# A change to a kernel

A Trainium2 kernel in raw Bass. Each change is traced through the code before it is run; then its result is given, and at the end why.

## The inputs

The reference program's inputs, by name, type and shape:

~~~text
x: float32 [625, 1024]
src: int32 [20000]
dst: int32 [20000]
edge_type_8: int32 [20000]
L0_gnn_W: float32 [1024, 1024]
L0_gnn_a: float32 [1, 2048]
L1_gnn_weight: float32 [8, 1024, 1024]
L1_gnn_root: float32 [1024, 1024]
L1_gnn_bias: float32 [1024]
L1_gnn_w_gate: float32 [2048, 1024]
L1_gnn_b_gate: float32 [1024]
~~~

## The kernel

This version passes the check below. Parts that the changes do not touch are left out, as marked.

~~~python
import concourse.bass as bass
from concourse import mybir
from contextlib import ExitStack
def gat_rgcn_kernel(nc, dst_cols, src_cols, type_cols, dst_units, xT, x, weights, a, bias, b_gate, counts_dram, out):
    f32 = mybir.dt.float32
    f32r = mybir.dt.float32r
    bf16 = mybir.dt.bfloat16
    f16 = mybir.dt.float16
    i32 = mybir.dt.int32
    i16 = mybir.dt.int16
    ALU = mybir.AluOpType
    ACT = mybir.ActivationFunctionType
    X = mybir.AxisListType.X
    ds = bass.ds
    N, D = x.shape
    P = 128
    KT = D // P
    NT = -(-N // P)
    NP = NT * P
    H2 = D // 2
    R = counts_dram.shape[0]
    EPS = 1e-5
    SLOPE = 0.1
    FLT_MAX = 3.4028234e38
    TILES = dst_cols.shape[1]
    BODY = 5
    ALL_TILES = -(-TILES // BODY) * BODY
    STARTS = ALL_TILES - BODY + 1
    LOOP_END = STARTS * (ALL_TILES // BODY)
    SUB = 2
    UNITS = dst_units.shape[0]
    WIN = P // R
    WINDOWS = NP // WIN
    PER = P // WIN
    CODES = NT * R
    SPLIT = NP // 2
    NE = N + N % 2
    NCOL = [(0, 320), (320, NE - 320)]
    PART_S = (NT + 1) // 2
    RING = 4
    RING_A = 3
    STEPS = R + 1
    ITEMS = 1 + 2 * KT
    GB = 3
    SUMS = 2 * KT
    def rows(t):
        return P if t < NT - 1 else N - P * (NT - 1)
    C_dram = nc.dram_tensor("C_dram", (R, NT, P, NP), f32, kind="Internal").ap()
    edges_dram = nc.dram_tensor("edges_dram", (2, NP), f32, kind="Internal").ap()
    ctx = ExitStack()
    with ctx:
        def sem(name):
            return ctx.enter_context(nc.semaphore(name))
        def sb(name, shape, dt, where=ctx):
            return where.enter_context(nc.sbuf_tensor(name, shape, dt))
        M_hi = [sb("M_hi0", [P, KT, NP], f32r)]
        M_lo = [sb("M_lo0", [P, KT, NP], f32r)]
        w_ring = sb("w_raw", [P, RING, H2], f32)
        w_raw = [w_ring[:, b, :] for b in range(RING)]
# ... lines 60 to 71 left out
        h_sum = sb("h_sum", [P, NT, 2], f32)
        h_sq = sb("h_sq", [P, NT], f32)
        h_neg_mean = sb("h_neg_mean", [P, NT], f32)
        y_sum = sb("y_sum", [P, NT], f32)
        y_sq = sb("y_sq", [P, NT], f32)
        neg_mean = sb("neg_mean", [P, NT], f32)
        dots = sb("dots", [P, 4 * NT], f32)
        root_of = dots[:, 0:2]
        root_part = dots[:, 2:4]
        root_bits = dots[:, 4:6].bitcast(i32)
        spare_col = dots[:, 6:8]
        key = sb("key", [P, ALL_TILES], f32)
        table = sb("table", [P, NP], f16)
        ident = ident_r[:, :].bitcast(f32)
        ones = ones_r[:, :].bitcast(f32)
        pick = pick_r[:, :].bitcast(f32)
        with ExitStack() as first:
            xT_raw = sb("xT_raw", [P, KT, N], f32, first)
            iota_i = sb("iota_i", [P, NP], i32, first)
            h_raw = sb("h_raw", [P, NT, H2], f32, first)
        M1 = sb("M1", [P, 2, KT, NP], f32r)
        M_lo.append(M1[:, 0, :, :])
        M_hi.append(M1[:, 1, :, :])
        h_parts = M1[:, :, :, :].rearrange("p s a b -> p s (a b)").rearrange("p s (l t n) -> p (s l) t n", l=2, t=NT)
        def h_part(low, half, t, p=P):
            return h_parts[0:p, 2 * half + low, t, :]
        with ExitStack() as early:
            oh_s = sb("oh_s", [P, ALL_TILES * P], bf16, early)
            Cst = [None, sb("Cst1", [P, NT, R, P], f32r, early)]
            Cst[0] = sb("Cst0", [P, NT, R, P], f32r, early)
            lohi_row = sb("lohi_row", [1, WINDOWS], i32, early)
            zeros = sb("zeros", [P, P], bf16, early)
# ... lines 104 to 110 left out
                part_col = sb("part_col", [P, 1], f32, setup)
                win_edge = sb("win_edge", [P, 2], f32, setup)
# ... lines 113 to 121 left out
            hot = sb("hot", [P, BODY * NP], bf16, early)
# ... lines 123 to 131 left out
                col_sum = sb("col_sum", [P, NP], f32, agg)
                col_parts = sb("col_parts", [P, 2, NP], f32r, agg)
                x1_lo = sb("x1_lo", [P, NT, D], f32r, agg)
            with ExitStack() as elu:
                gt = [sb(f"gt{b}", [P, D], f32, elu) for b in range(2)]
                et = [sb(f"et{b}", [P, D], f32, elu) for b in range(2)]
            xf = sb("xf", [P, NT, D], f32, late)
            last_raw = [sb(f"last_raw{k}", [P, H2], f32, late) for k in range(KT)]
            space2 = sb("space2", [P, NT * D - KT * H2], f32, late)
            u = sb("u", [P, NT, D], f32, late)
            z = sb("z", [P, NT, D], f32, late)
            x1_hi = sb("x1_hi", [P, NT, D], f32r, late)
        hots_in = [hot[:, :], w_ring[:, :, :].rearrange("p b n -> p (b n)").bitcast(bf16)[:, 0:BODY * NP]]
        def one_hot(w, s, c0=0, c=NP):
            return hots_in[w % 2][:, s * NP + c0:s * NP + c0 + c]
        edge_rows = table[0:2, :].bitcast(f32)
        g_parts = [m[:, :, :].rearrange("p a b -> p (a b)") for m in (M_hi[0], M_lo[0])]
        def last_w(low, k):
            return g_parts[low][:, k * H2:(k + 1) * H2]
        ps = ctx.enter_context(nc.psum_tensor("ps", [P, 8 * H2], f32))
        def bank(b, p=P, c0=0, c=H2):
            return ps[0:p, b * H2 + c0:b * H2 + c0 + c]
        def pair(b, p=P):
            return ps[0:p, 2 * b * H2:2 * (b + 1) * H2]
        def xw_bank(t):
            return t if t < NT - 1 else 7
        SUM_BANK = 7
        SUM_COLS = [(0, PART_S * P), (PART_S * P, NP)]
        sum_rows = al_bc[0:2, 0:PART_S * P]
        def turn_bank(j, part):
            return 6 if (j, part) == (NT - 1, 1) else 4
        def turn_blocks(part):
            return (0, PART_S) if part == 0 else (PART_S, NT)
        def hp_pair(t):
            return (0, 1, 2, 3, 2)[t]
        def x1T_pair(t):
            return (1, 0, 1, 3, 2)[t]
# ... lines 169 to 180 left out
        pool_consts = sem("pool_consts")
# ... lines 182 to 192 left out
        window_copied = sem("window_copied")
# ... lines 194 to 254 left out
        SEG_Z = 2
        SEG_U = 4
        SEG_G = SEG_U + 2 * STEPS
        def chunk_rows(n, k):
            block = n // 2 if n < SEG_Z else STEPS + 2 if n < SEG_U else n // 2 - 1
            return block * D + k * P, (n % 2) * H2
        def used_before(n):
            return n * (KT - 1)
        def filled(n):
            return n * NT + NT
        def last_bank(t):
            return 5 + t if t < GB else t - GB
        Q = H2 // 2
        AHEAD = 5
        SPREAD = 8
        DOTS_AHEAD = 7
        WARM = 7
        TILEWISE = [(k, t) for t in range(NT) for k in range(AHEAD, KT)]
        def items(w):
            return TILEWISE[len(TILEWISE) * w // SPREAD:len(TILEWISE) * (w + 1) // SPREAD] if w < SPREAD else []
        def tile_w(t):
            return [w for w in range(SPREAD) if (KT - 1, t) in items(w)][0]
        DRAINS = [(t, piece) for t in range(NT) for piece in range(3)]
        DRAIN_FROM = tile_w(0) + 1
        def drains(w):
            n = 2 * (w - DRAIN_FROM) - 1
            return DRAINS[max(n, 0):max(n + 2, 0)]
        AL_W = DRAIN_FROM + len(DRAINS) // 2 + 1
        E_W, MULT_W = [], []
# ... lines 284 to 286 left out
        def hp_w(j):
            return MULT_W[j] + 3 if j < NT - 2 else WINDOWS
        TWINS = AL_W + 2
        def window_bank(w):
            return 2 if w >= TWINS and (WINDOWS - w) % 2 == 0 else 5
        def last_in_pair(w):
            return max([v for v in range(w) if window_bank(v) == window_bank(w)], default=-1)
        PE_ENGINE, DVE_ENGINE = mybir.EngineType.PE, mybir.EngineType.DVE
        def window_range(engine, w):
            why = "a start and a count of passes over the edge list, worked out above"
            return nc.values_load(lohi_row[0:1, w:w + 1], engines=(engine,), min_val=0, max_val=LOOP_END - 1,
                                  skip_runtime_bounds_check_because=why)
        block = ctx.enter_context(nc.Block())
        @block.sync
        def _(sp):
            def load_chunk(n, k, at=None, first=False):
                if not first:
                    sp.wait_ge(w_lo_done, 8 * n + k - RING + 1)
                r0, c0 = at or chunk_rows(n, k)
                sp.dma_start(w_raw[k % RING][:, :], weights[ds(r0, P), c0:c0 + H2]).then_inc(raw_here[k % RING], 16)
            def load_ahead(n, last=False):
                for k in range(KT):
                    if k < KT - RING:
                        load_chunk(n, k + RING)
                    elif not last:
                        load_chunk(n + 1, k + RING - KT)
            def flush(j):
                sp.wait_ge(window_copied, PER * (j + 1) + 1)
                for m in range(NT):
                    sp.dma_start(C_dram[:, m, :, j * P:(j + 1) * P].rearrange("r p n -> p r n"),
                                 Cst[j % 2][:, m, :, :].bitcast(f32)).then_inc(flushed[j], 16)
            def load_counts(i):
                sp.dma_start(C_hi[:, :, :].bitcast(f32), C_dram[ds(i, 1), :, :, :].rearrange("o m p n -> p (o m) n"))\
                  .then_inc(c_here, 16)
            for k in range(KT):
                load_chunk(0, k, first=k < RING)
                if k > 0:
                    sp.dma_start(xT_raw[:, k, :], xT[k * P:(k + 1) * P, :]).then_inc(xT_here[k], 16)
                if k == RING - 1:
                    sp.dma_start(units_i[:, :], dst_units).then_inc(edges_here, 16)
# ... lines 327 to 338 left out
            for t in range(NT):
                even = P if t < NT - 1 else rows(t) // 16 * 16
                sp.dma_start(u[0:even, t, :], x[t * P:t * P + even, :]).then_inc(x_here[t], 16)
                if even < rows(t):
                    sp.dma_start(u[even:rows(t), t, :], x[t * P + even:N, :]).then_inc(x_here[t], 16)
            sp.wait_ge(window_copied, WINDOWS + 1)
            for k in range(RING):
                load_chunk(SEG_Z, k)
# ... lines 347 to 365 left out
            def step_loads(i, odd, last):
                for h in range(2):
# ... lines 368 to 370 left out
                    if h == 1:
                        sp.wait_ge(edges_read, i + 1)
                        sp.dma_start(edges_dram[1 - odd, :].rearrange("(b n) -> b n", b=2), edge_rows).then_inc(edges_stored, 16)
                    for k in range(RING):
                        load_chunk(n + 1, k, at=((i + 1 + h) * D + k * P, (1 - h) * H2))
# ... lines 376 to 390 left out
            for k in range(KT):
                r0, c0 = chunk_rows(SEG_G + 1, k)
                sp.dma_start(last_raw[k][:, :], weights[ds(r0, P), c0:c0 + H2]).then_inc(last_here[k], 16)
                if k % 2 == 1:
                    load_chunk(SEG_G, RING + k // 2)
            for t in range(NT - 1):
                sp.wait_ge(y2_done, t + 1)
                sp.dma_start(out[t * P:(t + 1) * P, :], u[:, t, :]).then_inc(out_done, 16)
            even = rows(NT - 1) // 16 * 16
            for half in range(2):
                c = slice(half * H2, (half + 1) * H2)
                sp.wait_ge(y2_done, NT + half)
                sp.dma_start(out[P * (NT - 1):P * (NT - 1) + even, c], u[0:even, NT - 1, c]).then_inc(out_done, 16)
            sp.wait_ge(out_done, 16 * (NT + 3))
        @block.gpsimd
        def _(pool):
            pool.iota(iota_i[:, :], pattern=[[1, CODES], [P // 2, WIN]], base=0, channel_multiplier=0).then_inc(pool_consts, 1)
            pool.iota(part_col[:, :], pattern=[[0, 1]], base=0, channel_multiplier=1,
                      allow_small_or_imprecise_dtypes=True).then_inc(pool_consts, 1)
            pool.iota(iota_s[:, :], pattern=[[1, P]], base=0, channel_multiplier=0,
                      allow_small_or_imprecise_dtypes=True).then_inc(pool_consts, 1)
            pool.iota(iota_up[:, :, :], pattern=[[1, SUB], [SUB, UNITS]], base=1, channel_multiplier=0,
                      allow_small_or_imprecise_dtypes=True).then_inc(pool_consts, 1)
            pool.iota(iota_down[:, :, :], pattern=[[-1, SUB], [-SUB, UNITS]], base=1000, channel_multiplier=0,
                      allow_small_or_imprecise_dtypes=True).then_inc(pool_consts, 1)
            pool.iota(iota_body[:, :], pattern=[[BODY, ALL_TILES // BODY]], base=0, channel_multiplier=0,
                      allow_small_or_imprecise_dtypes=True).then_inc(pool_consts, 1)
            def split_chunk(n, k):
                pool.wait_ge(w_hi_done, 8 * n + k + 1)
                pool.tensor_tensor(w_lo[k % RING][:, :], w_raw[k % RING][:, :], w_hi[k % RING][:, :].bitcast(f32),
                                   ALU.subtract).then_inc(w_lo_done, 1)
            def last_chunk(k):
                pool.wait_ge(last_hi_done, k + 1)
                pool.tensor_tensor(last_w(1, k), last_raw[k][:, :], last_w(0, k).bitcast(f32),
                                   ALU.subtract).then_inc(last_lo_done, 1)
            def split_ahead(n, last=False):
                for k in range(KT):
                    if k < KT - RING:
                        split_chunk(n, k + RING)
                    elif not last:
                        split_chunk(n + 1, k + RING - KT)
            pool.wait_ge(window_counted, WINDOWS)
            for k in range(RING):
                split_chunk(SEG_Z, k)
            def x1_low(t):
                pool.wait_ge(x1_hi_done, t + 1)
                pool.tensor_tensor(x1_lo[0:rows(t), t, :], u[0:rows(t), t, :], x1_hi[0:rows(t), t, :].bitcast(f32),
                                   ALU.subtract).then_inc(x1_lo_done, 1)
# ... lines 439 to 455 left out
            split_ahead(SEG_U + 2 * R)
            pool.wait_ge(g_drained, ITEMS + ITEMS * R)
            for k in range(KT):
                split_chunk(SEG_U + 2 * R + 1 + (k + RING) // KT, (k + RING) % KT)
# ... lines 460 to 475 left out
        def _(act):
            act.dma_start(xT_raw[:, 0, :], xT[0:P, :]).then_inc(xT_here[0], 16)
            act.sem_inc(window_copied, 1)
            def split_chunk(n, k, first=False):
                act.wait_ge(raw_here[k % RING], 32 * n + 16 * (k // RING) + 16)
                if not first:
                    m, j = (n, k - RING) if k >= RING else (n - 1, k + KT - RING)
                    if j == KT - 1:
                        act.wait_ge(u_ready, filled(m))
                    else:
                        act.wait_ge(w_used, used_before(m) + j + 1)
                nc.scalar.copy(w_hi[k % RING][:, :], w_raw[k % RING][:, :]).then_inc(w_hi_done, 1)
            def split_ahead(n, last=False):
                for k in range(KT):
                    if k < KT - RING:
                        split_chunk(n, k + RING)
                    elif not last:
                        split_chunk(n + 1, k + RING - KT)
            for k in range(KT):
# ... lines 495 to 498 left out
                act.wait_ge(xT_here[k], 16)
                nc.scalar.copy(M_hi[0][:, k, 0:N], xT_raw[:, k, :]).then_inc(xT_hi_done, 1)
            for k in range(RING - 1):
                split_chunk(1, k)
            def copy_h(half, t):
                act.wait_ge(u_ready, NT * half + t + 1)
                if half == 1 and t > 0:
                    act.wait_ge(dot_done, 2 * t)
                nc.scalar.copy(h_part(0, half, t, rows(t)), bank(xw_bank(t), rows(t))).then_inc(h_hi_done, 1)
                if half == 0:
                    nc.scalar.copy(h_raw[0:rows(t), t, :], bank(xw_bank(t), rows(t))).then_inc(u_drained, 1)
            for t in range(NT):
                copy_h(0, t)
            for k in range(RING - 1, KT):
                split_chunk(1, k)
            def copy_window(w):
                j, v = divmod(w, PER)
                act.wait_ge(window_counted, w + 1)
                if v == 0 and j >= 2:
                    act.wait_ge(flushed[j - 2], 16 * NT)
                    act.wait_ge(turned, 2 * (j - 1))
                nc.scalar.copy(Cst[j % 2][:, :, :, v * WIN:(v + 1) * WIN].rearrange("p m r d -> p (m r) d")
                               .rearrange("p (b q) d -> p b q d", b=2),
                               ps[:, window_bank(w) * H2:(window_bank(w) + 2) * H2]
                               .rearrange("p (b n) -> p b n", b=2)[:, :, 0:SPLIT]
                               .rearrange("p b (q d) -> p b q d", d=WIN)).then_inc(window_copied, 1)
            def copy_summed(j, part):
                m0, m1 = turn_blocks(part)
                act.wait_ge(summed, 2 * j + part + 1)
                act.wait_ge(turned, 2 * j + part)
                nc.scalar.copy(all_r[:, 0:(m1 - m0) * P], bank(turn_bank(j, part), c=(m1 - m0) * P)).then_inc(summed_read, 1)
            def copy_turned(j, part):
                m0, m1 = turn_blocks(part)
                act.wait_ge(turned, 2 * j + part + 1)
                if j >= RING_A:
                    act.wait_ge(att_done, j - RING_A + 1)
                nc.scalar.copy(att16[:, j % RING_A, m0 * P:m1 * P], bank(turn_bank(j, part), c=(m1 - m0) * P)).then_inc(turned_read, 1)
            def add_ar(j):
                act.wait_ge(al_copied, 1)
                if j >= 2:
                    act.wait_ge(attT_lo_done, j - 1)
                nc.scalar.activation(tmp[j % 2][:, :], al_bc[:, :], ACT.Identity, bias=alr[:, NT + j:NT + j + 1])\
                  .then_inc(sum_done, 1)
            def exp_e(j):
                act.wait_ge(leaky_done, j + 1)
                nc.scalar.activation(tmp[j % 2][:, :], tmp[j % 2][:, :], ACT.Exp, scale=-1.0).then_inc(exp_done, 1)
            def att_high(j):
                act.wait_ge(att_done, j + 1)
                nc.scalar.copy(M_hi[0][:, j, :], tmp[j % 2][:, :]).then_inc(attT_hi_done, 1)
            for w in range(WINDOWS):
                copy_window(w)
# ... lines 550 to 558 left out
                if w == AL_W + 2:
                    act.wait_ge(al_ready, 1)
                    nc.scalar.copy(al_bc[:, :].rearrange("p (b n) -> p b n", b=2),
                                   pair(0).rearrange("p (b n) -> p b n", b=2)[:, :, 0:SPLIT]).then_inc(al_copied, 1)
                for j in range(NT):
                    if w == E_W[j]:
# ... lines 565 to 578 left out
            def exp_relu(t):
                act.wait_ge(hp_ready, t + 1)
                if t == 0:
                    act.wait_ge(rowsum_done, 1)
                if t >= 2:
                    act.wait_ge(y_done, t - 1)
                    act.wait_ge(y_sq_done, t - 1)
                s = rowsum[0:rows(t), t:t + 1]
                nc.scalar.activation(et[t % 2][0:rows(t), :], pair(hp_pair(t), rows(t)), ACT.Exp, scale=s).then_inc(elu_exp, 1)
                nc.scalar.activation(gt[t % 2][0:rows(t), :], pair(hp_pair(t), rows(t)), ACT.Relu, scale=s).then_inc(hp_read, 1)
            def square(t):
                r = slice(0, rows(t))
                act.wait_ge(y_done, t + 1)
                nc.scalar.activation(et[t % 2][r, :], u[r, t, :], ACT.Square, bias=neg_mean[r, t:t + 1],
                                     accum_out=y_sq[r, t:t + 1]).then_inc(y_sq_done, 1)
            act.wait_ge(eps_set, 1)
            def std(t0, t1):
                act.wait_ge(y_sq_done, t1)
                nc.scalar.activation(rstd[:, t0:t1], y_sq[:, t0:t1], ACT.Sqrt, bias=eps_col[:, :], scale=1.0 / D).then_inc(std_done, 1)
            def x1T_high(t):
                act.wait_ge(x1T_ready, t + 1)
                nc.scalar.copy(M_hi[0][:, :, t * P:t * P + rows(t)],
                               pair(x1T_pair(t)).rearrange("p (k n) -> p k n", k=KT)[:, :, 0:rows(t)]).then_inc(x1T_hi_done, 1)
# ... lines 602 to 619 left out
            def x1_high(t):
                nc.scalar.copy(x1_hi[0:rows(t), t, :], u[0:rows(t), t, :]).then_inc(x1_hi_done, 1)
            x1_high(0)
            split_chunk(SEG_Z, RING)
# ... lines 624 to 633 left out
            def sums_high(i, odd, half):
                for e in range(half * SUMS // 2, (half + 1) * SUMS // 2):
                    c0, cn = NCOL[e % 2]
                    act.wait_ge(g_ready, ITEMS * i + e + 2)
                    nc.scalar.copy(M_hi[1 - odd][:, e // 2, c0:c0 + cn], bank(5 + (e + 1) % GB, c=cn)).then_inc(sum_hi_done, 1)
            def step_work(i, odd):
                for half in range(2):
                    split_ahead(2 * i + SEG_U + half)
                    sums_high(i, odd, half)
# ... lines 643 to 645 left out
            def last_chunk(k):
                act.wait_ge(last_here[k], 16)
                if k == 0:
                    act.wait_ge(u_ready, filled(SEG_G - 1))
                nc.scalar.copy(last_w(0, k), last_raw[k][:, :]).then_inc(last_hi_done, 1)
            def tanh(t):
                nc.scalar.activation(u[0:rows(t), t, :], u[0:rows(t), t, :], ACT.Tanh).then_inc(tanh_done, 1)
            def turned_u(t, kh):
                act.wait_ge(uT_ready, kh * NT + t + 1)
                nc.scalar.copy(M_hi[1][:, 4 * kh:4 * kh + 4, t * P:t * P + rows(t)],
                               bank(5 + (kh * NT + t) % GB).rearrange("p (k n) -> p k n", k=4)[:, :, 0:rows(t)])\
                  .then_inc(uT_hi_done, 1)
# ... lines 658 to 705 left out
        def _(dve):
            steps = [0]
            def step(ins):
                steps[0] += 1
                ins.then_inc(dve_step, 1)
                dve.wait_ge(dve_step, steps[0])
# ... lines 712 to 714 left out
            dve.sem_inc(edges_back, 16)
            v.memset(ones, 1.0).then_inc(ones_set, 1)
            v.memset(pick[:, 0:3:2], 0.0)
            v.memset(pick[:, 1:2], 1.0)
            v.memset(zeros[:, :], 0.0)
            v.memset(eps_col[:, :], EPS).then_inc(eps_set, 1)
            v.memset(mv[:, :, :], 1.0)
            v.memset(scale[0][:, :], 1.0)
            v.memset(src_h[:, :, :], 0.0)
            v.memset(key[:, :], -1.0)
            v.memset(y_sq[:, :], 1.0)
            step(v.memset(dots[:, :], 0.0))
            dve.wait_ge(pool_consts, 6)
            v.tensor_scalar(table[:, :], iota_i[:, :], 1.0 / (P // 2), None, ALU.mult)
            v.tensor_scalar(ident_r[:, :], iota_s[:, :], part_col[:, :], None, ALU.is_equal)
            v.tensor_scalar(win_edge[:, 0:1], part_col[:, :], float(WIN), None, ALU.mult)
            step(v.tensor_scalar(win_edge[:, 1:2], part_col[:, :], float(WIN), float(WIN - 1), ALU.mult, ALU.add))
            def split_low(n, k):
                dve.wait_ge(w_hi_done, 8 * n + k + 1)
                v.tensor_tensor(w_lo[k % RING][:, :], w_raw[k % RING][:, :], w_hi[k % RING][:, :].bitcast(f32),
                                ALU.subtract).then_inc(w_lo_done, 1)
            def one_hots(c):
                t0, t1 = ALL_TILES * c // KT, ALL_TILES * (c + 1) // KT
                n = t1 - t0
                v.tensor_tensor(oh_s[:, t0 * P:t1 * P].rearrange("p (t a b) -> p t a b", a=P // 2, b=2),
                                iota_s[:, :].rearrange("p (a b) -> p a b", b=2).unsqueeze(1).broadcast_to([P, n, P // 2, 2]),
                                src_h[:, t0:t1, :].unsqueeze(2).broadcast_to([P, n, P // 2, 2]), ALU.is_equal).then_inc(oh_done, 1)
            def lows(k):
                dve.wait_ge(xT_hi_done, k + 1)
                v.tensor_tensor(M_lo[0][:, k, 0:N], xT_raw[:, k, :], M_hi[0][:, k, 0:N].bitcast(f32), ALU.subtract)\
                 .then_inc(xT_lo_done, 1)
                split_low(0, k)
            def unit_limits():
                dve.wait_ge(edges_here, 64)
                tiles_i = units_i[:, :].rearrange("u (s e) -> u s e", s=SUB)
                v.tensor_reduce(unit_mm[:, 0, :], tiles_i, X, ALU.max)
                step(v.tensor_reduce(unit_mm[:, 1, :], tiles_i, X, ALU.min))
                for c in range(2):
                    for h in range(SUB):
                        d = v.tensor_scalar(unit_diag[:, c, h, :], ident[0:UNITS, 0:UNITS], unit_mm[:, c, h:h + 1], None, ALU.mult)
                d.then_inc(units_diag_done, 1)
            def edge_keys():
                v.tensor_scalar(src_in[:, :], ints[:, 1, :], P - 1, None, ALU.bitwise_and)
                step(v.tensor_scalar(src_tile[:, :], ints[:, 1, :], 7, None, ALU.arith_shift_right))
                v.tensor_copy(src_h[:, 0:TILES, :], src_in[:, :].unsqueeze(2).broadcast_to([P, TILES, 2]))
                step(v.scalar_tensor_tensor(code_f[:, :], src_tile[:, :], float(R), ints[:, 2, :], ALU.mult, ALU.add))
                step(v.scalar_tensor_tensor(key[:, 0:TILES], code_f[:, :], 1.0 / (P // 2), ints[:, 0, :], ALU.mult, ALU.add))
# ... lines 762 to 798 left out
            dve.wait_ge(lohi_turned, 1)
            v.tensor_copy(lohi_row[:, :], ps[0:1, 6 * H2:6 * H2 + WINDOWS]).then_inc(row_done, 1)
            dve.wait_ge(row_done, 1)
            def low_h(t):
                r = slice(0, rows(t))
                dve.wait_ge(h_hi_done, t + 1)
                dve.wait_ge(u_drained, NT + t + 1)
                v.tensor_tensor(h_part(1, 0, t, rows(t)), h_raw[r, t, :], h_part(0, 0, t, rows(t)).bitcast(f32),
                                ALU.subtract).then_inc(h_lo_done, 1)
            def dot(half, lr, t, source, junk):
                r = slice(0, rows(t))
                at = (2 * half + lr) * NT + t
                v.scalar_tensor_tensor(junk[r, :], source, 1.0, a_bc[r, half * H2 + lr * D:half * H2 + lr * D + H2],
                                       ALU.mult, ALU.mult, accum_out=dots[r, at:at + 1]).then_inc(dot_done, 1)
            def dot_raw(n):
                t, lr = divmod(n, 2)
                if n > 0:
                    dve.wait_ge(dot_done, n)
                dot(0, lr, t, h_raw[0:rows(t), t, :], h_part(1, 1, NT - 1))
            def drain_h(t, piece):
                r = slice(0, rows(t))
                o = bank(xw_bank(t), rows(t))
                if piece < 2:
                    dve.wait_ge(h_hi_done, NT + t + 1)
                    dve.wait_ge(dot_done, 2 * NT + 2 * t)
                    dot(1, piece, t, o, M_lo[0][:, piece, 0:H2])
                else:
                    v.tensor_tensor(h_part(1, 1, t, rows(t)), o, h_part(0, 1, t, rows(t)).bitcast(f32),
                                    ALU.subtract).then_inc(u_drained, 1)
            def leaky(j):
                dve.wait_ge(sum_done, j + 1)
                v.scalar_tensor_tensor(tmp[j % 2][:, :], tmp[j % 2][:, :], SLOPE, tmp[j % 2][:, :], ALU.mult, ALU.max)\
                 .then_inc(leaky_done, 1)
            def att_mult(j):
                dve.wait_ge(exp_done, j + 1)
                dve.wait_ge(turned_read, 2 * j + 2)
                v.scalar_tensor_tensor(tmp[j % 2][:, :], tmp[j % 2][:, :], FLT_MAX, att16[:, j % RING_A, :], ALU.min, ALU.mult)\
                 .then_inc(att_done, 1)
            def att_low(j):
                dve.wait_ge(attT_hi_done, j + 1)
                v.tensor_tensor(M_lo[0][:, j, :], tmp[j % 2][:, :], M_hi[0][:, j, :].bitcast(f32), ALU.subtract)\
                 .then_inc(attT_lo_done, 1)
            dve.wait_ge(oh_done, KT)
            turns = [dve.alloc_register(f"dve_turn{g}") for g in range(2)]
            for turn in turns:
                dve.reg_mov(turn, 1)
            tile_at = dve.alloc_register("dve_tile_at")
            def hots(w):
                turn = turns[w % 2]
                n = dve.snap(turn, min_val=1, max_val=WINDOWS * ALL_TILES)
                tile = dve.snap(tile_at, min_val=0, max_val=ALL_TILES - BODY)
                for s in range(BODY):
                    dve.wait_ge(counted[w % 2][s], n)
                    v.tensor_scalar(one_hot(w, s), table[:, :], float(WIN * w),
                                    key[:, ds(tile + s, 1)], ALU.add, ALU.is_equal).then_inc(built[w % 2][s], 1)
                dve.reg_add(turn, turn, 1)
                dve.reg_add(tile_at, tile_at, BODY)
            for w in range(WINDOWS):
                first_pass = window_range(DVE_ENGINE, w)
                dve.reg_mod(tile_at, first_pass, STARTS)
                if w == 1:
                    dve.wait_ge(w_lo_done, 2 * KT)
                with dve.Fori(first_pass, LOOP_END, STARTS + BODY):
                    hots(w)
                if w == 0:
                    split_low(1, AHEAD)
# ... lines 865 to 897 left out
            dve.wait_ge(sums_ready, 1)
            v.tensor_scalar(rowsum[:, :], bank(SUM_BANK, c=NT), EPS, None, ALU.add).then_inc(sums_read, 1)
            dve.wait_ge(sums_read, 1)
            v.reciprocal(rowsum[:, :], rowsum[:, :]).then_inc(rowsum_done, 1)
            def add_elu(t):
                r = slice(0, rows(t))
                dve.wait_ge(x_here[t], 16 if t < NT - 1 else 32)
                dve.wait_ge(elu_exp, t + 1)
                dve.wait_ge(hp_read, t + 1)
                step(v.scalar_tensor_tensor(gt[t % 2][r, :], et[t % 2][r, :], 1.0, gt[t % 2][r, :], ALU.min, ALU.add))
                step(v.scalar_tensor_tensor(u[r, t, :], gt[t % 2][r, :], -1.0, u[r, t, :], ALU.add, ALU.add,
                                            accum_out=y_sum[r, t:t + 1]))
                v.tensor_scalar(neg_mean[r, t:t + 1], y_sum[r, t:t + 1], -1.0 / D, None, ALU.mult).then_inc(y_done, 1)
            def inverse_std(t0, t1):
                guess = rstd[:, t0:t1]
                dve.wait_ge(y_sq_done, t1)
                step(v.tensor_scalar(root_of, y_sq[:, t0:t1], 1.0 / D, EPS, ALU.mult, ALU.add))
                step(v.tensor_scalar(root_bits, root_of.bitcast(i32), 1, None, ALU.arith_shift_right))
                step(v.tensor_scalar(guess.bitcast(i32), root_bits, -1.0, 1597463007.0, ALU.mult, ALU.add))
                for _ in range(3):
                    step(v.tensor_tensor(root_part, root_of, guess, ALU.mult))
                    step(v.scalar_tensor_tensor(root_part, root_part, -0.5, guess, ALU.mult, ALU.mult))
                    step(v.scalar_tensor_tensor(guess, root_part, 1.5, guess, ALU.add, ALU.mult))
            def inverted_std(t0, t1, batch):
                dve.wait_ge(std_done, batch)
                step(v.reciprocal(rstd[:, t0:t1], rstd[:, t0:t1]))
            def normalize(t0, t1):
                for t in range(t0, t1):
                    r = slice(0, rows(t))
                    v.tensor_scalar(u[r, t, :], u[r, t, :], neg_mean[r, t:t + 1], rstd[r, t:t + 1], ALU.add, ALU.mult)\
                     .then_inc(x1_done, 1)
            def x1T_low(t):
                dve.wait_ge(x1T_hi_done, t + 1)
                v.tensor_tensor(M_lo[0][:, :, t * P:t * P + rows(t)],
                                pair(x1T_pair(t)).rearrange("p (k n) -> p k n", k=KT)[:, :, 0:rows(t)],
                                M_hi[0][:, :, t * P:t * P + rows(t)].bitcast(f32), ALU.subtract).then_inc(x1T_lo_done, 1)
# ... lines 934 to 956 left out
            def add_u(i, odd, half, t):
                r = slice(0, rows(t))
                if t == 0 and half == 0:
                    dve.wait_ge(edges_back, 16 * i + 16)
                    v.reciprocal(scale[odd][:, :], scale[odd][:, :]).then_inc(scale_ready, 1)
                    dve.wait_ge(scale_ready, i + 1)
                dve.wait_ge(u_ready, 2 * NT * i + NT * (SEG_U + half) + t + 1)
                v.scalar_tensor_tensor(u[r, t, half * H2:(half + 1) * H2], bank(t, rows(t)), scale[odd][r, t:t + 1],
                                       u[r, t, half * H2:(half + 1) * H2], ALU.mult, ALU.add).then_inc(u_drained, 1)
            def column_sums(i):
                dve.wait_ge(c_here, 16 * i + 16)
                v.tensor_reduce(col_sum[:, :], C_hi[:, :, :].bitcast(f32).rearrange("p m n -> p n m"), X, ALU.add)\
                 .then_inc(col_step, 1)
                dve.wait_ge(col_step, 3 * i + 1)
                v.tensor_copy(col_parts[:, 0, :], col_sum[:, :]).then_inc(col_step, 1)
                dve.wait_ge(col_step, 3 * i + 2)
                v.tensor_tensor(col_parts[:, 1, :], col_sum[:, :], col_parts[:, 0, :].bitcast(f32), ALU.subtract).then_inc(col_step, 1)
            def edge_counts(i):
                dve.wait_ge(g_ready, ITEMS * i + 1)
                v.tensor_scalar(edge_rows, bank(5, 2, c=SPLIT), 1.0, None, ALU.max).then_inc(g_drained, 1)
                dve.wait_ge(g_drained, ITEMS * (i + 1) + 1)
                dve.sem_inc(edges_read, 1)
            def sum_low(i, odd, e):
                c0, cn = NCOL[e % 2]
                dve.wait_ge(sum_hi_done, SUMS * i + e + 1)
                v.tensor_tensor(M_lo[1 - odd][:, e // 2, c0:c0 + cn], bank(5 + (e + 1) % GB, c=cn),
                                M_hi[1 - odd][:, e // 2, c0:c0 + cn].bitcast(f32), ALU.subtract).then_inc(g_drained, 1)
            def step_work(i, odd):
                for half in range(2):
                    if half == 0:
                        column_sums(i)
                    add_u(i, odd, half, 0)
                    if half == 0:
                        edge_counts(i)
                    for n in range(SUMS // 2):
                        sum_low(i, odd, half * SUMS // 2 + n)
                        if n < NT - 1:
                            add_u(i, odd, half, n + 1)
# ... lines 995 to 1007 left out
            def minus_x(t):
                r = slice(0, rows(t))
                dve.wait_ge(tanh_done, t + 1)
                dve.wait_ge(xf_done, t + 1)
                step(v.tensor_tensor(u[r, t, :], u[r, t, :], xf[r, t, :], ALU.subtract))
            def gated(o, r, t, c):
                step(v.tensor_tensor(o, o, z[r, t, c], ALU.add))
                step(v.tensor_tensor(o, o, u[r, t, c], ALU.mult))
            def gate(t, half, from_bank):
                r, c = slice(0, rows(t)), slice(half * H2, (half + 1) * H2)
                dve.wait_ge(u_ready, NT * (SEG_G + half) + t + 1)
                o = bank(from_bank, rows(t))
                gated(o, r, t, c)
                v.scalar_tensor_tensor(u[r, t, c], xf[r, t, c], 2.0, o, ALU.mult, ALU.add,
                                       accum_out=h_sum[r, t, half:half + 1]).then_inc(u_drained, 1)
                dve.wait_ge(u_drained, NT * (SEG_G + half) + t + 1 + NT)
            quarters = stats[:, 0:2, :, :].rearrange("p a b s -> p (a b) s")
            def gate_quarter(q, from_bank, from_col):
                t = NT - 1
                r, c = slice(0, rows(t)), slice(q * Q, (q + 1) * Q)
                at = NT * SEG_G + NT if q < 2 else NT * SEG_G + 2 * NT + q - 2
                dve.wait_ge(u_ready, at)
                o = bank(from_bank, rows(t), c0=from_col, c=Q)
                if q < 3:
# ... lines 1032 to 1037 left out
            def normalized(t, mean, op):
                r = slice(0, rows(t))
                dve.wait_ge(std2_done, t + 1)
                step(v.reciprocal(rstd[r, t:t + 1], rstd[r, t:t + 1]))
                v.tensor_scalar(u[r, t, :], u[r, t, :], mean, rstd[r, t:t + 1], op, ALU.mult).then_inc(y2_done, 1)
# ... lines 1043 to 1074 left out
        def _(pe):
            mm = nc.tensor.matmul
            for g in range(2):
                for s in range(BODY):
                    pe.sem_inc(counted[g][s], 1)
            def product_item(k, t, lhs_hi, lhs_lo, opens, closes_, to=None):
                c = slice(t * P, t * P + rows(t))
                o = bank(t if to is None else to, rows(t))
                mm(o, lhs_hi[:, k, c], w_hi[k % RING][:, :], start=opens, stop=False)
                mm(o, lhs_lo[:, k, c], w_hi[k % RING][:, :], start=False, stop=False)
                last = mm(o, lhs_hi[:, k, c], w_lo[k % RING][:, :], start=False, stop=closes_)
                if closes_:
                    last.then_inc(u_ready, 1)
                elif t == NT - 1:
                    last.then_inc(w_used, 1)
            def xw_item(half, k, t):
                if t == 0:
                    pe.wait_ge(w_lo_done, 8 * half + k + 1)
                    if half == 0:
                        pe.wait_ge(xT_lo_done, k + 1)
                if k == 0:
                    pe.wait_ge(u_drained, NT * half + t + 1)
                product_item(k, t, M_hi[0], M_lo[0], k == 0, k == KT - 1, to=xw_bank(t))
            def chunk_items(*ks):
                for k in ks:
                    for t in range(NT):
                        xw_item(0, k, t)
# ... lines 1102 to 1128 left out
                          unit_diag[:, c, :, :].rearrange("u s v -> u (s v)"), start=True, stop=True)
            last.then_inc(units_bcast, 1)
            chunk_items(4, 5, 6)
            pe.wait_ge(lohi_done, 1)
            mm(ps[0:1, 6 * H2:6 * H2 + WINDOWS], lohi[:, 7:8], ident[0:WINDOWS, 0:WINDOWS],
               start=True, stop=True).then_inc(lohi_turned, 1)
            chunk_items(7)
            for k in range(AHEAD):
                for t in range(NT):
                    xw_item(1, k, t)
            def sum_counts(j, part):
                m0, m1 = turn_blocks(part)
                pe.wait_ge(window_copied, PER * (j + 1) + 1)
                if turn_bank(j, part) == 4:
                    pe.wait_ge(turned_read, 2 * j + part)
                o = bank(turn_bank(j, part), c=(m1 - m0) * P).rearrange("p (m n) -> p m n", n=P)
                for r in range(R):
                    last = mm(o, ident_r[:, :], Cst[j % 2][:, m0:m1, r, :], start=r == 0, stop=r == R - 1)
                last.then_inc(summed, 1)
            def turn_sums(j, part):
                m0, m1 = turn_blocks(part)
                pe.wait_ge(summed_read, 2 * j + part + 1)
                for m in range(m1 - m0):
                    last = mm(bank(turn_bank(j, part), c0=m * P, c=P), all_r[:, m * P:(m + 1) * P], ident_r[:, :], start=True, stop=True)
                last.then_inc(turned, 1)
            def att_h(t, d, half):
                c, k = slice(t * P, t * P + rows(t)), slice(0, rows(d))
                o = bank(2 * hp_pair(t) + half, rows(t))
                mm(o, M_hi[0][k, d, c], h_parts[k, 2 * half, d, :], start=d == 0, stop=False)
                mm(o, M_lo[0][k, d, c], h_parts[k, 2 * half, d, :], start=False, stop=False)
                return mm(o, M_hi[0][k, d, c], h_parts[k, 2 * half + 1, d, :], start=False, stop=d == NT - 1)
            def row_sums(d):
                k = slice(0, rows(d))
                for m, att in enumerate((M_hi[0], M_lo[0])):
                    for b, (c0, c1) in enumerate(SUM_COLS):
                        last = mm(bank(SUM_BANK, 2, c=c1 - c0), pick_r[k, 1 - b:3 - b], att[k, d, c0:c1],
                                  start=d == 0 and m == 0 and b == 0, stop=d == NT - 1, skip_group_check=True)
                if d == NT - 1:
                    last.then_inc(sum_rows_ready, 1)
            def turn_row_sums():
                pe.wait_ge(sum_rows_read, 1)
                for t in range(NT):
                    b = 0 if t < PART_S else 1
                    c0 = t * P - SUM_COLS[b][0]
                    last = mm(bank(SUM_BANK, c0=t, c=1), sum_rows[:, c0:c0 + P], ident[0:2, b:b + 1], start=True, stop=True)
                last.then_inc(sums_ready, 1)
            pe.wait_ge(row_done, 1)
            pe.wait_ge(oh_done, KT)
            turns = [pe.alloc_register(f"pe_turn{g}") for g in range(2)]
            for turn in turns:
                pe.reg_mov(turn, 1)
            edge_at = pe.alloc_register("pe_edge_at")
            def counts(w):
                turn = turns[w % 2]
                n = pe.snap(turn, min_val=1, max_val=WINDOWS * ALL_TILES)
                edge = pe.snap(edge_at, min_val=0, max_val=(ALL_TILES - BODY) * P)
                for s in range(BODY):
                    pe.wait_ge(built[w % 2][s], n)
                    for c in range(2):
                        last = mm(bank(window_bank(w) + c, c=SPLIT), oh_s[:, ds(edge + s * P, P)],
                                  one_hot(w, s, c * SPLIT, SPLIT),
                                  start=False, stop=False, skip_group_check=True)
                    last.then_inc(counted[w % 2][s], 1)
                pe.reg_add(turn, turn, 1)
                pe.reg_add(edge_at, edge_at, BODY * P)
            for w in range(WINDOWS):
                first_pass = window_range(PE_ENGINE, w)
                pe.reg_mod(edge_at, first_pass, STARTS)
                pe.reg_mul(edge_at, edge_at, P)
                pe.wait_ge(window_copied, last_in_pair(w) + 2)
                if w == TWINS + (WINDOWS - TWINS) % 2:
                    pe.wait_ge(u_drained, 2 * NT + 4)
                for c in range(2):
# ... lines 1202 to 1228 left out
            def turn_x1(t):
                pe.wait_ge(x1_done, t + 1)
                for k in range(KT):
                    last = nc.tensor.transpose(pair(x1T_pair(t))[:, k * P:k * P + rows(t)], u[0:rows(t), t, k * P:(k + 1) * P],
                                               ident[0:rows(t), 0:rows(t)])
                last.then_inc(x1T_ready, 1)
            E = NT - 1
            pe.wait_ge(window_copied, WINDOWS)
            for half in range(2):
                att_h(1, 0, half)
# ... lines 1239 to 1255 left out
            for t in range(NT):
# ... lines 1257 to 1271 left out
                if t == 3:
                    pe.wait_ge(hp_read, 2)
                    turn_x1(0)
                    turn_x1(1)
            def product(n, lhs_hi, lhs_lo, before, open_=True, close=True, sums_before=None):
                for k in range(KT):
                    pe.wait_ge(w_lo_done, 8 * n + k + 1)
                    if sums_before is not None:
                        pe.wait_ge(g_drained, sums_before + 1 + 2 * (k + 1))
                    for t in range(NT):
                        if k == 0 and open_ and before is not None:
                            pe.wait_ge(u_drained, before + t + 1)
                        product_item(k, t, lhs_hi, lhs_lo, open_ and k == 0, close and k == KT - 1)
            def z_items(k, tiles):
                pe.wait_ge(w_lo_done, 8 * SEG_Z + k + 1)
                for t in tiles:
                    product_item(k, t, M_hi[0], M_lo[0], k == 0, k == KT - 1)
# ... lines 1289 to 1332 left out
            def step_work(i, odd):
                for half in range(2):
                    n = 2 * i + SEG_U + half
                    product(n, M_hi[odd], M_lo[odd], 2 * NT * i + NT * (SEG_U + half),
                            sums_before=ITEMS * i if half == 0 else None)
                    aggregate(i, half)
# ... lines 1339 to 1341 left out
            def turn_u(t, kh):
                it = kh * NT + t
                pe.wait_ge(u_drained, NT * (SEG_G - 2 + kh) + t + 1 + NT)
                if it >= GB:
                    pe.wait_ge(uT_lo_done, it - GB + 1)
                for k in range(4):
                    last = nc.tensor.transpose(bank(5 + it % GB, c0=k * P, c=rows(t)),
                                               u[0:rows(t), t, (4 * kh + k) * P:(4 * kh + k + 1) * P],
                                               ident[0:rows(t), 0:rows(t)])
                last.then_inc(uT_ready, 1)
# ... lines 1352 to 1382 left out
def kernel(**inputs):
# ... lines 1384 to 1393 left out
    def padded(v, fill):
        row = np.full((tiles * 128,), fill, np.int32)
        row[:edges] = v
        return row
# ... lines 1398 to 1413 left out
    args = [nc.dram_tensor(name, v.shape, mybir.dt.from_np(v.dtype), kind="ExternalInput").ap() for name, v in arrays.items()]
    counts = nc.dram_tensor("counts_dram", (relations, -(-n // 128), 128, 128 * -(-n // 128)), mybir.dt.int16, kind="Internal").ap()
    out = nc.dram_tensor("out", (n, d), mybir.dt.float32, kind="ExternalOutput").ap()
# ... lines 1417 to 1419 left out
~~~

## The check

Each version is built for the chip and then run in the instruction-level simulator with its race detector on. The run must end, and the outputs must be finite and agree with the reference within bounds. A version can fail by a data race, a semaphore race, a deadlock, NaN or inf, wrong values, a read of memory that it has not written, or a refusal by the build. The simulator fills memory that was never written with NaN and refuses most reads of bytes that still belong to an earlier tile.

## Change 1, to the kernel above

~~~diff
--- before.py
+++ after.py
@@ -30,10 +30,13 @@
     SUB = 2
     UNITS = dst_units.shape[0]
     WIN = P // R
-    WINDOWS = NP // WIN
+    WINDOWS = N // WIN
+    WIDE = WINDOWS - 2
     PER = P // WIN
     CODES = NT * R
     SPLIT = NP // 2
+    HOT = NP + CODES
+    assert N == WINDOWS * WIN + 1
     NE = N + N % 2
     NCOL = [(0, 320), (320, NE - 320)]
     PART_S = (NT + 1) // 2
@@ -43,6 +46,10 @@
     ITEMS = 1 + 2 * KT
     GB = 3
     SUMS = 2 * KT
+    def win_at(w):
+        return WIN * w + (w > WIDE)
+    def cols(w):
+        return HOT if w == WIDE else NP
     def rows(t):
         return P if t < NT - 1 else N - P * (NT - 1)
     C_dram = nc.dram_tensor("C_dram", (R, NT, P, NP), f32, kind="Internal").ap()
@@ -81,13 +88,13 @@
         root_bits = dots[:, 4:6].bitcast(i32)
         spare_col = dots[:, 6:8]
         key = sb("key", [P, ALL_TILES], f32)
-        table = sb("table", [P, NP], f16)
+        table = sb("table", [P, HOT], f16)
         ident = ident_r[:, :].bitcast(f32)
         ones = ones_r[:, :].bitcast(f32)
         pick = pick_r[:, :].bitcast(f32)
         with ExitStack() as first:
             xT_raw = sb("xT_raw", [P, KT, N], f32, first)
-            iota_i = sb("iota_i", [P, NP], i32, first)
+            iota_i = sb("iota_i", [P, HOT], i32, first)
             h_raw = sb("h_raw", [P, NT, H2], f32, first)
         M1 = sb("M1", [P, 2, KT, NP], f32r)
         M_lo.append(M1[:, 0, :, :])
@@ -141,10 +148,10 @@
             u = sb("u", [P, NT, D], f32, late)
             z = sb("z", [P, NT, D], f32, late)
             x1_hi = sb("x1_hi", [P, NT, D], f32r, late)
-        hots_in = [hot[:, :], w_ring[:, :, :].rearrange("p b n -> p (b n)").bitcast(bf16)[:, 0:BODY * NP]]
+        hots_in = [hot[:, :], w_ring[:, :, :].rearrange("p b n -> p (b n)").bitcast(bf16)[:, 0:BODY * HOT]]
         def one_hot(w, s, c0=0, c=NP):
-            return hots_in[w % 2][:, s * NP + c0:s * NP + c0 + c]
-        edge_rows = table[0:2, :].bitcast(f32)
+            return hots_in[w % 2][:, s * cols(w) + c0:s * cols(w) + c0 + c]
+        edge_rows = table[0:2, 0:NP].bitcast(f32)
         g_parts = [m[:, :, :].rearrange("p a b -> p (a b)") for m in (M_hi[0], M_lo[0])]
         def last_w(low, k):
             return g_parts[low][:, k * H2:(k + 1) * H2]
@@ -311,7 +318,7 @@
                     elif not last:
                         load_chunk(n + 1, k + RING - KT)
             def flush(j):
-                sp.wait_ge(window_copied, PER * (j + 1) + 1)
+                sp.wait_ge(window_copied, min(PER * (j + 1), WINDOWS) + 1)
                 for m in range(NT):
                     sp.dma_start(C_dram[:, m, :, j * P:(j + 1) * P].rearrange("r p n -> p r n"),
                                  Cst[j % 2][:, m, :, :].bitcast(f32)).then_inc(flushed[j], 16)
@@ -404,7 +411,8 @@
             sp.wait_ge(out_done, 16 * (NT + 3))
         @block.gpsimd
         def _(pool):
-            pool.iota(iota_i[:, :], pattern=[[1, CODES], [P // 2, WIN]], base=0, channel_multiplier=0).then_inc(pool_consts, 1)
+            pool.iota(iota_i[:, 0:NP], pattern=[[1, CODES], [P // 2, WIN]], base=0, channel_multiplier=0).then_inc(pool_consts, 1)
+            pool.iota(iota_i[:, NP:HOT], pattern=[[1, CODES]], base=WIN * (P // 2), channel_multiplier=0).then_inc(pool_consts, 1)
             pool.iota(part_col[:, :], pattern=[[0, 1]], base=0, channel_multiplier=1,
                       allow_small_or_imprecise_dtypes=True).then_inc(pool_consts, 1)
             pool.iota(iota_s[:, :], pattern=[[1, P]], base=0, channel_multiplier=0,
@@ -517,7 +525,11 @@
                 if v == 0 and j >= 2:
                     act.wait_ge(flushed[j - 2], 16 * NT)
                     act.wait_ge(turned, 2 * (j - 1))
-                nc.scalar.copy(Cst[j % 2][:, :, :, v * WIN:(v + 1) * WIN].rearrange("p m r d -> p (m r) d")
+                d0 = win_at(w) - j * P
+                if w == WIDE:
+                    nc.scalar.copy(Cst[j % 2][:, :, :, d0 + WIN].rearrange("p m r -> p (m r)"),
+                                   bank(window_bank(w) + 1, c0=SPLIT, c=CODES))
+                nc.scalar.copy(Cst[j % 2][:, :, :, d0:d0 + WIN].rearrange("p m r d -> p (m r) d")
                                .rearrange("p (b q) d -> p b q d", b=2),
                                ps[:, window_bank(w) * H2:(window_bank(w) + 2) * H2]
                                .rearrange("p (b n) -> p b n", b=2)[:, :, 0:SPLIT]
@@ -724,11 +736,13 @@
             v.memset(key[:, :], -1.0)
             v.memset(y_sq[:, :], 1.0)
             step(v.memset(dots[:, :], 0.0))
-            dve.wait_ge(pool_consts, 6)
+            dve.wait_ge(pool_consts, 7)
             v.tensor_scalar(table[:, :], iota_i[:, :], 1.0 / (P // 2), None, ALU.mult)
             v.tensor_scalar(ident_r[:, :], iota_s[:, :], part_col[:, :], None, ALU.is_equal)
-            v.tensor_scalar(win_edge[:, 0:1], part_col[:, :], float(WIN), None, ALU.mult)
-            step(v.tensor_scalar(win_edge[:, 1:2], part_col[:, :], float(WIN), float(WIN - 1), ALU.mult, ALU.add))
+            v.tensor_scalar(win_edge[:, 0:1], part_col[:, :], float(WIDE), None, ALU.is_gt)
+            step(v.tensor_scalar(win_edge[:, 1:2], part_col[:, :], float(WIDE), float(WIN - 1), ALU.is_ge, ALU.add))
+            for c in range(2):
+                step(v.scalar_tensor_tensor(win_edge[:, c:c + 1], part_col[:, :], float(WIN), win_edge[:, c:c + 1], ALU.mult, ALU.add))
             def split_low(n, k):
                 dve.wait_ge(w_hi_done, 8 * n + k + 1)
                 v.tensor_tensor(w_lo[k % RING][:, :], w_raw[k % RING][:, :], w_hi[k % RING][:, :].bitcast(f32),
@@ -849,7 +863,7 @@
                 tile = dve.snap(tile_at, min_val=0, max_val=ALL_TILES - BODY)
                 for s in range(BODY):
                     dve.wait_ge(counted[w % 2][s], n)
-                    v.tensor_scalar(one_hot(w, s), table[:, :], float(WIN * w),
+                    v.tensor_scalar(one_hot(w, s, c=cols(w)), table[:, 0:cols(w)], float(win_at(w)),
                                     key[:, ds(tile + s, 1)], ALU.add, ALU.is_equal).then_inc(built[w % 2][s], 1)
                 dve.reg_add(turn, turn, 1)
                 dve.reg_add(tile_at, tile_at, BODY)
@@ -1138,7 +1152,7 @@
                     xw_item(1, k, t)
             def sum_counts(j, part):
                 m0, m1 = turn_blocks(part)
-                pe.wait_ge(window_copied, PER * (j + 1) + 1)
+                pe.wait_ge(window_copied, min(PER * (j + 1), WINDOWS) + 1)
                 if turn_bank(j, part) == 4:
                     pe.wait_ge(turned_read, 2 * j + part)
                 o = bank(turn_bank(j, part), c=(m1 - m0) * P).rearrange("p (m n) -> p m n", n=P)
@@ -1185,8 +1199,9 @@
                 for s in range(BODY):
                     pe.wait_ge(built[w % 2][s], n)
                     for c in range(2):
-                        last = mm(bank(window_bank(w) + c, c=SPLIT), oh_s[:, ds(edge + s * P, P)],
-                                  one_hot(w, s, c * SPLIT, SPLIT),
+                        n_c = SPLIT if c == 0 else cols(w) - SPLIT
+                        last = mm(bank(window_bank(w) + c, c=n_c), oh_s[:, ds(edge + s * P, P)],
+                                  one_hot(w, s, c * SPLIT, n_c),
                                   start=False, stop=False, skip_group_check=True)
                     last.then_inc(counted[w % 2][s], 1)
                 pe.reg_add(turn, turn, 1)
~~~

### Trace

1. The diff by hunk.
 - Constants: `WINDOWS = N // WIN`, `WIDE = WINDOWS - 2`, `HOT = NP + CODES`, and an assert on N.
 - Helpers `win_at` and `cols`.
 - `table` and `iota_i` widen to HOT.
 - `hots_in[1]` is cut from `w_ring` at BODY * HOT. `one_hot` strides by `cols(w)`. `edge_rows` takes `table[0:2, 0:NP]`.
 - `flush` and `sum_counts` wait on `min(PER * (j + 1), WINDOWS) + 1`.
 - A seventh iota fills `iota_i[:, NP:HOT]`, and the DVE waits for `pool_consts` 7.
 - `copy_window` uses `d0` and adds an ACT copy for WIDE.
 - `win_edge` is computed with comparisons.
 - The DVE one-hot and the PE counts use the wider second half.

2. Sizes. `hp_pair` has five entries, so NT = 5 and NP = 640. `for k in range(4)` in `turn_u`, with `4 * kh + k`, gives KT = 8 and H2 = 512. N and R come from the shapes of `x` and `counts_dram`; here they are inferred. `copy_h(1, t)` waits only for `dot_done` 2t, which protects `h_raw` tiles up to t-1. Stack placement puts `h_raw` at 32N + 2560 under M1, and the half-1 high part starts at 20480. That wait matches N = 625 (`h_raw` at 22560). The assert with WIN = 16 and R = 8 then gives WINDOWS = 39, WIDE = 37, CODES = 40, HOT = 680.

3. Does `one_hot` fit for the wide window? Window 37 is odd, so it uses `hots_in[1]`. The ring holds 4 * 512 * 4 = 8192 bytes, or 4096 bf16, and 5 * 680 = 3400. The last slice is 2720..3400. `hot` itself keeps 3200 elements, which would be too small for an even WIDE. Under the inferred N that case does not arise.

4. Ring ownership. The old view already reached into `w_raw[3]` (6144 bytes on, ending at 6400) and now ends at 6800. Window 1 waits `w_lo_done` 2 * KT, so the subtractions of earlier chunks are complete. The SEG_Z loads wait `window_copied` WINDOWS + 1, meaning all 39 windows. No new overlap in time.

5. Table values. The first iota yields code + 64 * d at column code * 16 + d. The new one yields code + 1024. Times 1/64 this is 16 + code/64, at most 16 + 39/64. In fp16 the spacing in 16..32 is 1/64, so each is exact. At 32 odd codes would round, but WIN is 16. Adding `float(win_at(w))` = 592 matches key = dst + code/64 for dst = 608.

6. `pool_consts`: two iotas into `iota_i`, then part_col, iota_s, iota_up, iota_down and iota_body, seven increments. The wait of 7 covers all before `table` is computed.

7. Window edges. Column 0 first holds p > 37, column 1 holds (p >= 37) + 15. The `step` on the second waits for its completion, and the first stands ahead of it in the VectorE's strict FIFO. Then 16p is added, each under `step`. Window 36: 576..591. Window 37: 592..608. Window 38: 609..624. This equals `win_at` and covers N - 1 = 624.

8. PSUM width. `n_c` is 320 for c = 0 and 360 for c = 1, within 512. `window_bank(37)`: 39 - 37 = 2, even, so banks 2 and 3. The extras sit in bank 3, columns 320..359. Are they started cleanly? The matmuls use `start=False`, and the opener begins at the left-out lines after `for c in range(2):`. If it has `start=True` over 320 columns and 128 partitions, the Trainium skill on PSUM says the bits of the whole 2 KiB bank are cleared in those quadrants, so the first count overwrites the extra columns and later ones add. The opener is unseen, so this rests on its form. Window 37 must get at least one pass.

9. Copying. For w = 37, j = 4 and d0 = 592 - 512 = 80. The main copy fills 80..95 and the new copy fills column 96 for 5 * 8 = 40 pairs, merging strides 1024 and 128 legally. Window 38 has d0 = 97 and fills 97..112. Nothing overlaps or is skipped. Both ACT copies follow `window_counted` 38. The increment is on the second, and ScalarE is a strict FIFO, so `window_copied` covers both before PE may reuse banks 2 and 3.

10. Columns 113..127 of tile 4 are no longer rewritten. Do they hold NaN? `Cst[0]` was completely written for j = 0 and 2, so they hold tile 2's finite counts. In attention the turned sums put those destinations in partitions 113..127. `att_h` and `row_sums` read `slice(0, rows(d))`, with rows(4) = 113. In the steps, `NCOL` reaches NE = 626, one stale column, while products take `t * P + rows(t)`. The `scalar_tensor_tensor` in `add_u` reads scale only in `rows(t)`. `aggregate` is left out, but a stale destination column stays its own column. The stale data is finite and discarded.

11. Waits. `window_copied` starts at 1 and ends at 40. For j = 4 the limit is min(40, 39) + 1 = 40, reachable. For j = 3 it is 33, as before. The bank alternation moves: first use of bank 2 is w = 13, and `TWINS + (WINDOWS - TWINS) % 2` = 12 + 1 = 13 carries the `u_drained` wait there. Window 38 uses banks 5 and 6; PE waits `window_copied` WINDOWS = 39, so window 37 has left bank 3 before `att_h(1, 0, half)` writes banks 2 and 3.

12. Does the widened `iota_i` upset the overlay? `h_raw` moves from 22560 to 22720. `copy_h(1, t)` writes up to 22528 + 2048t, still below tile t, and tile t-1 is protected by `dot_done` 2t. The upper end moves from 32800 to 32960, inside low parts written by the DVE itself after its dots. `edge_rows` remains [2, 320]. `table` itself grows by 80 bytes a partition; the total cannot be formed.

13. Forecast: nothing in the printed lines breaks. The riskiest access is the read of bank 3, columns 320..359. It is closed in order by `act.wait_ge(window_counted, w + 1)` and in content by a bank-wide clear. The remaining doubts are the hidden opener, the hidden schedule lists `E_W` and `MULT_W` with one window fewer, and the parity of WIDE. A pass is expected.

Verdict before the run: it passes the check (chance of passing: 82 in 100).

### Result

The version failed with a data race.

~~~text
RaceCondition: Single-core race (core 0)
WRITE(w_raw) without proper synchronization with prior op READ(w_raw) which is PE instruction #844, but this WRITE is only synchronized with PE instructions through #843.
Prior Instruction I-7581 :  PE Matmult out=[dt.float32@ps_set+1024:[[4096, 128], [1, 320]]] in=[dt.bfloat16@w_raw_set+640:[[4096, 128], [1, 320]], dt.bfloat16@oh_s_set:R[PE_tmp_7579][[20480, 128], [1, 128]]] start_tensor_calc=False stop_tensor_calc=False tile_size=(128, 128) tile_position=(0, 0) 
Current Instruction I-4139 : DVE TensorScalarPtr out=[dt.bfloat16@w_raw_set:[[4096, 128], [1, 680]]] in=[dt.float16@table_set:[[680, 128], [1, 680]], 592, dt.float32@key_set:R[DVE_tmp_4142][[160, 128], [1, 1]]] op0=AluOpType.add reverse0=False op1=AluOpType.is_equal reverse1=False apply_transpose=False is_tensor_scalar_addr=False is_scalar_tensor_tensor=False is_tensor_tensor_scan=False negate_second_output=False  update:S[built1_0]++1
~~~

## Trying a fix

The current instruction writes `w_raw_set` elements 0..679, adds 592 and increments `built1_0`: slot 0 of window 37. The prior one, PE #844, reads 320 elements from +640 into `ps_set+1024`, bank 2: slot 1, first half, of an earlier odd window, namely 35. `one_hot` strides by `cols(w)`, 640 there but 680 in window 37, so the new slot 0 covers 640..679 of the old slot 1. `hots` waits only for `counted[1][0]`, which covers slot 0's matmuls, hence synchronization only through #843. The new slots 1 to 3 run into old slots 2 to 4 likewise. Each half of `hots_in` needs one stride for all its windows. HOT for the odd half fits its BODY * HOT view; `hot` stays at NP. The change to `one_hot` set the fault off; extra waits would leave the layouts mismatched.

~~~diff
--- before.py
+++ after.py
@@ -37,5 +37,5 @@
     SPLIT = NP // 2
     HOT = NP + CODES
-    assert N == WINDOWS * WIN + 1
+    assert N == WINDOWS * WIN + 1 and WIDE % 2 == 1
     NE = N + N % 2
     NCOL = [(0, 320), (320, NE - 320)]
@@ -151,5 +151,6 @@
         hots_in = [hot[:, :], w_ring[:, :, :].rearrange("p b n -> p (b n)").bitcast(bf16)[:, 0:BODY * HOT]]
         def one_hot(w, s, c0=0, c=NP):
-            return hots_in[w % 2][:, s * cols(w) + c0:s * cols(w) + c0 + c]
+            at = s * (HOT if w % 2 == WIDE % 2 else NP) + c0
+            return hots_in[w % 2][:, at:at + c]
         edge_rows = table[0:2, 0:NP].bitcast(f32)
         g_parts = [m[:, :, :].rearrange("p a b -> p (a b)") for m in (M_hi[0], M_lo[0])]
~~~

Every odd window now puts slot s at 680 * s, so a write touches only bytes whose last readers `counted[1][s]` covers. Normal windows end at element 3360 and the wide one at 3400, inside the 4096 of `w_ring`; even windows keep 3200. No count or space total changes. The extended assert holds for WIDE = 37. The remaining risk is a second fault that this one hid: the left-out bank opener, the schedule lists, or stale columns in left-out code. Chance of passing: 86 in 100.

The patched version passed the check.

The run confirms that one stride per half of `hots_in` removes the race and that nothing behind it fails the check; the patched version was not run on a chip. The patch cures the fault, adds no wait and keeps the wide window. One phrase is too wide: "only bytes whose last readers `counted[1][s]` covers" fails for window 1, where `w_lo_done` at 2 * KT covers the weight chunks' readers. "Each half of `hots_in` needs one stride for all its windows" is too strict: in window 37, a further wait for `counted[1][s + 1]` to reach n before slots 0 to 3 are written would also order the writes after the old reads. The assert, not tested alone, refuses an even `WIDE`, for which `hot` is too small.

## Why change 1 failed

The deciding rule comes from the code's own protocol: the wait for `counted[w % 2][s]` covers the last matmuls of slot s and those that PE issued before them, but not the matmuls of the slots after s in the same pass. Before the change every window used the stride NP, so slot s was the same 640 elements in every window of one parity, and `counted[w % 2][s]` guarded all of them. A chip would be exposed too (not run): the Trainium skill's page on the architecture calls unsynchronised concurrent access a real hazard, and clobbered one-hots would give wrong counts.

The trace in hindsight. Step 4 went wrong with "No new overlap in time". It considered the ring only against the weight chunks and never set window 37 against window 35 in the same buffer. Step 3 quoted a last slice of 2720..3400 and checked only that it fits, without asking whether slot s meant the same bytes in every odd window.

The printed `s * cols(w) + c0` beside `dve.wait_ge(counted[w % 2][s], n)` was enough to see it: the stride depends on the window, while the wait goes by slot alone.

Step 13 was therefore false in "nothing in the printed lines breaks" and named the wrong riskiest access, bank 3, columns 320..359. The parity doubt in steps 3 and 13 was sound as a restriction, and the patched version asserts it, but it is not this failure.

To carry over. When one user of a rotating buffer gets a different slot stride or width, compare its byte range per slot with the previous user's ranges, and check that the semaphore waited on covers every old slot the new write touches.
